# A change to a kernel

A Trainium2 kernel in raw Bass. Each change is traced through the code before it is run; then its result is given, and at the end why.

## The inputs

The reference program's inputs, by name, type and shape:

~~~text
x: float32 [16, 112, 256]
ctx_1024: float32 [16, 375, 256]
fside_BxSxS2_0: float32 [16, 112, 375]
mask_BxSxS2_ik1: int32 [16, 112, 375]
g_xattn: float32 [1]
g_ffn: float32 [1]
L0_xattn_wq_k: float32 [256, 256]
L0_xattn_wq_b: float32 [256]
L0_xattn_wk_k: float32 [256, 256]
L0_xattn_wk_b: float32 [256]
L0_xattn_wv_k: float32 [256, 256]
L0_xattn_wv_b: float32 [256]
L0_xattn_wo_k: float32 [256, 256]
L0_xattn_wo_b: float32 [256]
L0_ffn_norm_weight: float32 [256]
L0_ffn_router_w: float32 [8, 256]
L0_ffn_sw1: float32 [256, 1024]
L0_ffn_sb1: float32 [1024]
L0_ffn_sw2: float32 [1024, 256]
L0_ffn_sb2: float32 [256]
L0_ffn_ew1: float32 [8, 256, 1024]
L0_ffn_eb1: float32 [8, 1024]
L0_ffn_ew2: float32 [8, 1024, 256]
L0_ffn_eb2: float32 [8, 256]
~~~

## The kernel

This version passes the check below. Parts that the changes do not touch are left out, as marked.

~~~python
from contextlib import ExitStack
import concourse.bass as bass
from concourse import mybir
F32, F16, I32 = mybir.dt.float32, mybir.dt.float16, mybir.dt.int32
ALU = mybir.AluOpType
ACT = mybir.ActivationFunctionType
AX = mybir.AxisListType
P = 128
B, S, D = 16, 112, 256
S2, H = 375, 16
DH = D // H
T = B * S
NT = T // P
# ... lines 14 to 16 left out
ND = D // P
E, F = 8, 1024
NF = F // P
W2_CUTS = 4
TILE = 256
ST = T // TILE
RT = (2 * T + E * (TILE - 1)) // TILE
ZEROS = B - 4
# ... lines 25 to 33 stand in the diff
LEAD = 4
QB = 4
QC = B // QB
Q_TILES = [range(-(-c * QB * S // P), -(-(c + 1) * QB * S // P)) for c in range(QC)]
FIRST, OTHERS = slice(0, Q_TILES[0].stop), slice(Q_TILES[0].stop, NT)
W_ORDER = (1, 0, 2, 3)
HI, LO = 0, 1
PASSES = ((HI, HI), (HI, LO), (LO, HI))
QUAD = 4
ORDER = [h + d for h in range(0, H, 2 * QUAD) for d in (0, 2, 4, 6, 1, 3, 5, 7)]
SLOT = 64
STACK = 3 * DH
# ... lines 46 to 52 stand in the diff
DOUBLES = NT // 2
PJ_FROM = 11
def flamingo_block(nc, x, ctx, gp, mask, g_xattn, g_ffn, wq, bq, wk, bk, wv, bv, wo, bo, nw, router,
                   sw1, sb1, sw2, sb2, ew1, eb1, ew2, eb2, out):
    x_rows = x.rearrange("b s d -> (b s) d")
# ... lines 58 to 65 stand in the diff
        def sem(name):
            return st.enter_context(nc.semaphore(name))
        x_sb = sb("x_sb", [P, NT, D], F32)
        xnT = sb("xnT", [P, 2, ND, T], F16)
        oT = xnT
        x2T = xnT
# ... lines 72 to 78 stand in the diff
        qb = qb_words.bitcast(F16).rearrange("p (a j e t) -> p a j e t", a=2, j=H // 2, e=2)
# ... lines 80 to 86 stand in the diff
        kst_all = sb("kst", [P, H * S2], F16)
        kst = kst_all[:, :].rearrange("p (a j k) -> p a j k", a=2, j=H // 2)
        kT = sb("kT", [P, 2, ND, S2], F16)
        ctx_in = sb("ctx_in", [KP, 2, KC, D], F32)
        ctx_pair = sb("ctx_pair", [KP, 2, KC, D], F16)
        ctxT = sb("ctxT", [P, 2, ND, S2P], F16)
        mask_in = sb("mask_in", [S, 2, S2], I32)
# ... lines 94 to 98 left out
        XT = 2 * ND * TILE
        xT = probs_all[:, :].bitcast(F16)[:, 0:2 * XT]
# ... lines 101 to 106 left out
        wpair = sb("wpair", [P, 4, 2, ND, D], F16)
# ... lines 108 to 111 left out
        bv_high = sb("bv_high", [BV_ROWS[1] + 1, D], F16)
        bv_rows = sb("bv_rows", [P, D], F16)
        bv_ones = sb("bv_ones", [P, P], F16)
        bo_bc = sb("bo_bc", [P, D], F32)
        nw_bc = sb("nw_bc", [P, D], F32)
        b1 = sb("b1", [P, NF, E + 1], F32)
# ... lines 118 to 120 left out
        routerT = sb("routerT", [P, 2, ND, E], F16)
        gates = sb("gates", [P, 2], F32)
        ident = sb("ident", [P, P], F32)
        ident16 = sb("ident16", [P, P], F16)
        tri = sb("tri", [P, P], F16)
        ones16 = sb("ones16", [P, P], F16)
# ... lines 127 to 129 left out
        rt = sb("rt", [P, 6, NT, E], F32)
        order = sb("order", [P, E], F32)
        before = sb("before", [P, 2, NTP + NT, E], F32)
        top = sb("top", [P, 10, NT], F32)
        count16 = sb("count16", [P, 3, NT, E], F16)
        est = sb("est", [P, 6, E + E], F32)
# ... lines 136 to 144 stand in the diff
        wstage = w2s[:, :, :].rearrange("p (n c) d -> p n c d", n=4)
        b1_in = w1s[0:E + 1, 0]
        w1 = sb("w1", [P, 2, 2, ND, F], F16)
        w2 = sb("w2", [P, 2, 2, NF, D], F16)
        PAD = 2 * DH
        values_pad = [w[0:KP, 1].rearrange("p a n c -> p (a n c)").bitcast(F32)[:, 0:KC * (H + 1) * PAD].rearrange(
            "p (c n) -> p c n", c=KC) for w in (w1, w2)]
# ... lines 152 to 158 stand in the diff
        in_x, in_w = [sem(f"in_x{n}") for n in range(QC)], [sem(f"in_wa{n}") for n in range(4)]
        in_small, in_bias = sem("in_small"), sem("in_bias")
        in_ctx = [sem(f"in_ctx{p}") for p in range(2)]
        in_mask = [sem(f"in_mask{p}") for p in range(2)]
        in_gp = [sem(f"in_gp{p}") for p in range(2)]
        consts = sem("consts")
        dve_step, act_step = sem("dve_step"), sem("act_step")
        dve_ask, act_ask, act_gave = sem("dve_ask"), sem("act_ask"), sem("act_gave")
# ... lines 167 to 188 left out
        z_done = sem("z_done")
        gap_zero, pad_zero, sent_zero, sum_zero = sem("gap_zero"), sem("pad_zero"), sem("sent_zero"), sem("sum_zero")
        cnt_made, rank_mm, slot_made, tiles_made, scattered = (
            sem("cnt_made"), sem("rank_mm"), sem("slot_made"), sem("tiles_made"), sem("scattered"))
        in_w1, in_w2 = sem("in_w1"), sem("in_w2")
        in_b2 = sem("in_b2")
        sb2_added = sem("sb2_added")
        sw_hi, sw_lo = sem("sw_hi"), sem("sw_lo")
        w1_hi, w1_lo, w2_hi, w2_lo = sem("w1_hi"), sem("w1_lo"), sem("w2_hi"), sem("w2_lo")
        xT_in, words_sent = sem("xT_in"), sem("words_sent")
# ... lines 199 to 206 stand in the diff
            return ps[0:rows, n, 0:cols]
        POOL_HEADS = (2, 6, 8, 12)
        NPOOL, NDVE = len(POOL_HEADS), H - len(POOL_HEADS)
        def by_pool(n):
            return sum(m <= n for m in POOL_HEADS)
        def by_dve(n):
# ... lines 213 to 216 left out
        def turned_ctx(k, at):
            return ps[:, at, 0:KC * P].bitcast(F16).rearrange("p (a c n) -> p a c n", a=2, c=KC)
# ... lines 219 to 221 left out
        def _(sp):
            w_of = (wq, wk, wv, wo)
            def load_x(n):
                tiles = slice(Q_TILES[n].start, Q_TILES[n].stop)
                rows = slice(tiles.start * P, tiles.stop * P)
                sp.dma_start(x_sb[:, tiles], x_rows[rows].rearrange("(i p) d -> p i d", p=P)).then_inc(in_x[n], 16)
            def load_attention_weights(n):
                sp.dma_start(wstage[:, n], w_of[n].rearrange("(c p) n -> p c n", p=P)).then_inc(in_w[n], 16)
            def load_context(b, p):
                sp.dma_start(ctx_in[:, p], ctx[bass.ds(b, 1)].rearrange("a (c p) d -> p (a c) d", p=KP)).then_inc(in_ctx[p], 16)
            def load_mask(b, p):
                sp.dma_start(mask_in[:, p], mask[bass.ds(b, 1)].rearrange("a q k -> q (a k)")).then_inc(in_mask[p], 16)
            def load_group_prob(b, p):
                sp.dma_start(gp_in[:, p], gp[bass.ds(b, 1)].rearrange("a q k -> q (a k)")).then_inc(in_gp[p], 16)
# ... lines 236 to 261 left out
            def store_keys(b, m):
                high, low = sp.compute_val(7 * b + 1 + KEYS0 + m), sp.compute_val(2 * b + 1 + m)
                rows = k_scratch[bass.ds(b, 1), m * H // ND:(m + 1) * H // ND].rearrange("a h (d n) k -> (a h d) n k", n=3)
                sp.wait_ge(in_x[0], 16)
                sp.wait_ge(prep_act, high)
                sp.dma_start(rows[:, 0:2], kT[:, HI, m].unsqueeze(1).to_broadcast([P, 2, S2])).then_inc(k_out[m], 16)
                sp.wait_ge(in_x[0], 16)
                sp.wait_ge(prep_lo, low)
                sp.dma_start(rows[:, 2], kT[:, LO, m]).then_inc(k_out[m], 16)
            def stack_keys(b, p, m):
                stored = sp.compute_val(32 * b + 32)
                sp.wait_ge(in_x[0], 16)
                sp.wait_ge(k_out[m], stored)
                heads = k_scratch[bass.ds(b, 1), m * H // ND:(m + 1) * H // ND].rearrange("a h r k -> (a h) r k")
                for par in range(2):
                    lo, pairs = par * SLOT, slice(m * H // 2 // ND, (m + 1) * H // 2 // ND)
# ... lines 278 to 287 left out
            def store_queries(c):
                cols = slice(c * QB * S, (c + 1) * QB * S)
                for m in range(ND):
                    rows = q_scratch[m * H // ND:(m + 1) * H // ND, :, cols].rearrange("h (d n) t -> (h d) n t", n=3)
                    sp.wait_ge(q_hi, ND * c + m + 1)
                    sp.dma_start(rows[:, 0:3:2], qT[:, HI, m, cols].unsqueeze(1).to_broadcast([P, 2, QB * S])).then_inc(q_out[c], 16)
                    sp.wait_ge(q_lo, ND * c + m + 1)
                    sp.dma_start(rows[:, 1], qT[:, LO, m, cols]).then_inc(q_out[c], 16)
            def load_queries(b, p):
                for par in range(2):
                    sp.dma_start(qb[par * SLOT:par * SLOT + STACK, p, :, par, 0:S],
                                 q_scratch[:, :, bass.ds(b * S, S)].rearrange("(j e) r t -> e r j t", e=2)[par]).then_inc(q_in[p], 16)
            store_queries(0)
            for m in range(ND):
                store_keys(0, m)
            sp.wait_ge(gap_zero, 2)
            sp.wait_ge(q_out[0], 64)
            load_queries(0, 0)
            for m in range(ND):
                stack_keys(0, 0, m)
# ... lines 308 to 314 stand in the diff
                sp.wait_ge(ctx_lo, next_t)
                load_context(t + 2, p)
            def next_mask(t, p):
                next_t = sp.compute_val(t + 1)
                sp.wait_ge(in_x[0], 16)
                sp.wait_ge(neg_made, next_t)
                load_mask(t + 2, p)
            def step(t, p, more=True):
                if not (isinstance(t, int) and t == 0):
                    turned, used, scored = sp.compute_val(7 * t + 1 + GP), sp.compute_val(NPOOL * t), sp.compute_val(H * t)
# ... lines 325 to 364 left out
            sp.wait_ge(w2_lo, 1)
            load_up(0)
            load_down(0)
            sp.wait_ge(av_made, H // QUAD * B + AT_FREE)
            sp.dma_start(b2_bc, eb2.partition_broadcast(P)).then_inc(in_b2, 16)
            load_up(1)
# ... lines 371 to 385 stand in the diff
                first = end
                if e + 2 < E:
                    load_up(e + 2)
                end = sp.value_load(tile_of[0:1, e + 1:e + 2], min_val=e + 1, max_val=RT)
                with sp.Fori(first, end) as r:
                    used, landed, named = sp.compute_val(NF * r + NF * (ST + 1)), sp.compute_val(16 * r + 32), sp.compute_val(2 * r + 1)
                    sp.wait_ge(in_x[0], 16)
                    sp.wait_ge(h_mm, used)
                    sp.wait_ge(in_x[0], 16)
# ... lines 395 to 401 stand in the diff
            turned, sent = sp.compute_val(end * 16 + 32), sp.compute_val(end * 16 + 16)
            sp.wait_ge(in_x[0], 16)
            sp.wait_ge(xT_in, turned)
            sp.wait_ge(in_x[0], 16)
            sp.wait_ge(words_sent, sent)
# ... lines 407 to 421 stand in the diff
            pool.wait_ge(consts, 1)
            pool.affine_select(out=ident[:, :], in_=ident[:, :], compare_op=ALU.not_equal, fill=1.0,
                               base=0, pattern=[[-1, P]], channel_multiplier=1).then_inc(consts, 1)
            pool.wait_ge(consts, 2)
            pool.tensor_copy(ident16[:, :], ident[:, :]).then_inc(consts, 1)
            pool.memset(ones16[:, :], 1.0).then_inc(consts, 1)
# ... lines 428 to 441 left out
            def make_neg(b, p, n):
                loaded = pool.compute_val(16 * n)
                pool.wait_ge(consts, 4)
                pool.wait_ge(in_mask[p], loaded)
                pool.tensor_scalar(neg[:, p], mask_in[:, p], 1.0e9, -1.0e9, ALU.mult, ALU.add).then_inc(neg_made, 1)
            def context_high(b, p, n, turned, chunks):
                loaded = pool.compute_val(16 * n)
# ... lines 449 to 453 left out
            def context_low(b, p):
                now = pool.compute_val(KC * b + KC)
                pool.wait_ge(consts, 4)
                pool.wait_ge(ctx_hi, now)
                pool.tensor_tensor(ctx_pair[:, LO], ctx_in[:, p], ctx_pair[:, HI], ALU.subtract).then_inc(ctx_lo, 1)
            context_high(0, 0, 1, None, slice(0, KC))
            context_low(0, 0)
            make_neg(0, 0, 1)
            context_high(1, 1, 1, 2 + CTX1, slice(0, KC))
            context_low(1, 1)
# ... lines 464 to 470 stand in the diff
                               base=0, pattern=[[-1, P]], channel_multiplier=1).then_inc(consts, 1)
            for e in range(E):
# ... lines 473 to 480 stand in the diff
                if loaded is not None:
                    loaded = pool.compute_val(16 * loaded)
                    pool.wait_ge(in_gp[p], loaded)
                pool.wait_ge(exp_made, now)
                pool.tensor_tensor(probs[:, n % PROBS], probs[:, n % PROBS], gp_in[:, p], ALU.mult).then_inc(gp_times, 1)
            def spread_inverse(t):
                now = pool.compute_val(t + 1)
                pool.wait_ge(consts, 4)
                pool.wait_ge(ri_made, now)
                if not (isinstance(t, int) and t == 0):
                    turned = pool.compute_val(t)
                    pool.wait_ge(rT_mm, turned)
                pool.tensor_copy(rrow[:, :, :], rinv[:, :].unsqueeze(2).to_broadcast([S, H, DH])).then_inc(rr_made, 1)
            def split_out(t):
                read, now = pool.compute_val(t + 1 + O_FREE), pool.compute_val(t + 1)
                cols = bass.ds(t * S, S)
# ... lines 497 to 503 left out
            def step(t, p, own, ahead, more=True, last=False, first=False):
                if more:
                    turned = pool.compute_val(7 * t + 8 + CTX1)
                for k, n in enumerate(POOL_HEADS):
# ... lines 508 to 510 left out
                    if k == 0 and not last:
                        done = pool.compute_val(H * t + SC_FREE)
# ... lines 513 to 515 left out
                    if k == 1 and more:
                        context_high(t + 2, p, own + 1, turned, slice(0, KC))
# ... lines 518 to 525 left out
            def add_out_bias(n):
# ... lines 527 to 529 left out
                if n * BIAS_TILES < NT:
                    tiles = slice(n * BIAS_TILES, min((n + 1) * BIAS_TILES, NT))
                    pool.tensor_tensor(x_sb[:, tiles], x_sb[:, tiles],
                                       bo_bc[:, :].unsqueeze(1).to_broadcast([P, tiles.stop - tiles.start, D]), ALU.add).then_inc(resid, 1)
            def split_shared(n):
# ... lines 535 to 541 left out
                if first:
                    cut = (slice(k // ND, k // ND + 1), slice(k % ND * F // ND, (k % ND + 1) * F // ND))
                    high, low, of = w1[:, 0, HI, cut[0], cut[1]], w1[:, 0, LO, cut[0], cut[1]], w1s[:, cut[0], cut[1]]
                else:
                    cut = slice(k * NF // W_CUTS, (k + 1) * NF // W_CUTS)
# ... lines 547 to 563 left out
            def split_down(n, p):
                pool.wait_ge(in_w2, 16 * n + 16)
                for k in range(W2_CUTS):
                    cut = slice(k * NF // W2_CUTS, (k + 1) * NF // W2_CUTS)
# ... lines 568 to 570 left out
            pool.wait_ge(in_small, 16 * SMALLS)
            for i in range(NT):
                if i == 3:
                    spread_inverse(B - 1)
                if i == 2 * (H - PJ_FROM) - 2:
                    split_out(B - 1)
# ... lines 577 to 583 stand in the diff
            pool.wait_ge(z_done, 16 * ZEROS)
            for i in range(NT):
                for j in range(2):
                    n = 2 * i + j
# ... lines 588 to 594 stand in the diff
            for e in range(E):
                first = pool.value_load(tile_of[0:1, e:e + 1], min_val=e, max_val=RT)
                end = pool.value_load(tile_of[0:1, e + 1:e + 2], min_val=e + 1, max_val=RT)
                if e + 1 < E:
                    summed = pool.compute_val(2 * first + 2 * ST)
# ... lines 600 to 612 stand in the diff
                act.wait_ge(in_w[n], 16)
                act.activation(wpair[:, n, HI], wstage[:, n], ACT.Copy, scale=0.25 if n == 0 else 1.0).then_inc(w_hi, 1)
            def turned_high(tiles):
                for i in tiles:
                    act.wait_ge(xn_T, i + 1)
                    act.activation(xnT[:, HI, :, i * P:(i + 1) * P], bank(i % 4, P, D).rearrange("p (c t) -> p c t", c=ND),
# ... lines 619 to 657 left out
            act.wait_ge(dve_ask, 1)
            act.activation(nrm[:, 1, FIRST], nrm[:, 0, FIRST], ACT.Sqrt).then_inc(act_gave, 1)
            weights_high(W_ORDER[1])
            act.wait_ge(small_T, 1)
            act.activation(bcol[:, 0:2], bank(PR[0], P, 4)[:, 0:2], ACT.Copy, scale=0.25).then_inc(small_out, 1)
# ... lines 663 to 668 left out
            act.wait_ge(dve_ask, 2)
            act.activation(nrm[:, 1, OTHERS], nrm[:, 0, OTHERS], ACT.Sqrt).then_inc(act_gave, 1)
# ... lines 671 to 688 left out
            act.activation(b1[:, :, :], bank(PT[0], P, NF * (E + 1)).rearrange("p (f e) -> p f e", f=NF), ACT.Copy).then_inc(small_out, 1)
            act.activation(routerT[:, HI], bank(PT[1], P, ND * E).rearrange("p (c e) -> p c e", c=ND), ACT.Copy).then_inc(small_out, 1)
            act.activation(gates[:, :], gates[:, :], ACT.Tanh).then_inc(act_gave, 1)
# ... lines 692 to 696 left out
            def step(t, p, first=False, t_next=True, t_after=True):
                act.wait_ge(rr_made, t + 1)
                for n in range(H):
                    act.wait_ge(sc_read, 16 * t + n + 1 + SC_FREE)
                    act.activation(probs[:, n % PROBS], probs[:, n % PROBS], ACT.Exp, bias=negmax[:, p, n:n + 1], scale=-1.0,
# ... lines 702 to 721 left out
            def center(tiles):
                for i in tiles:
                    act.wait_ge(x2_mean, i + 1)
                    act.activation(xn2[i], x_sb[:, i], ACT.Identity, bias=mv[:, i, 0:1], scale=-1.0).then_inc(n2_centered, 1)
            def normal_high(i):
                act.wait_ge(n2_made, i + 1)
                act.activation(xpair[:, i, 0:D], xn2[i], ACT.Copy, scale=nrm[:, 2, i:i + 1]).then_inc(n2_hi[0], 1)
            def turned(j):
                act.wait_ge(n2_T, 2 * j + 2)
                act.activation(x2T[:, :, :, 2 * j * P:2 * (j + 1) * P].rearrange("p a c t -> p (a c) t"),
                               ps[:, j % 4].bitcast(F16).rearrange("p (c t) -> p c t", t=2 * P), ACT.Copy).then_inc(n2_Ts, 1)
# ... lines 733 to 736 left out
            act.wait_ge(dve_ask, 3)
            act.activation(nrm[:, 1], nrm[:, 0], ACT.Sqrt).then_inc(act_gave, 1)
# ... lines 739 to 748 left out
            def activate(i, e):
                for f in range(NF):
                    act.wait_ge(h_mm, NF * i + (f | 1) + 1)
                    act.activation(hid32[:, f], ps[:, f // 2 % 4, f % 2 * TILE:(f % 2 + 1) * TILE], ACT.Relu,
                                   bias=b1[:, f, e:e + 1]).then_inc(h_relu, 1)
                    if f % 2 == 1:
                        two = slice(f - 1, f + 1)
# ... lines 756 to 765 stand in the diff
            end = act.value_load(tile_of[0:1, 0:1], min_val=0, max_val=RT)
            for e in range(E):
                first = end
                if e + 1 < E:
                    split_high(e + 2, e % 2)
                end = act.value_load(tile_of[0:1, e + 1:e + 2], min_val=e + 1, max_val=RT)
                with act.Fori(first, end) as r:
                    activate(r + ST, e)
        @block.tensor
        def _(pe):
# ... lines 776 to 778 left out
            def turn_x(tiles):
                for i in tiles:
# ... lines 781 to 931 left out
            for f in range(NF):
# ... lines 933 to 939 left out
            def project(i):
                made = -(-(i + 1) * P // S)
                pe.wait_ge(oT_hi, made)
                pe.wait_ge(oT_lo, made)
# ... lines 944 to 1016 left out
            def turn_normal(i):
# ... lines 1018 to 1021 left out
                to = ps[:, i // 2 % 4].bitcast(F16).rearrange("p (c t) -> p c t", t=2 * P)
                for c in range(2 * ND):
                    mm = pe.transpose(to[:, c, i % 2 * P:(i % 2 + 1) * P], xpair[:, i, c * P:(c + 1) * P], ident16[:, :])
                mm.then_inc(n2_T, 1)
            def hidden(p, rows, columns=range(NF)):
                for f in columns:
                    parts = [(w, a, k) for k in range(ND) for w, a in PASSES]
                    for j, (w, a, k) in enumerate(parts):
                        mm = pe.matmul(ps[:, f // 2 % 4, f % 2 * TILE:(f % 2 + 1) * TILE], w1[:, p, w, k, f * P:(f + 1) * P],
                                       rows(a, k), start=(j == 0), stop=(j == len(parts) - 1))
                    mm.then_inc(h_mm, 1)
            def shared_rows(i):
                return lambda a, k: x2T[:, a, k, bass.ds(i * TILE, TILE)]
# ... lines 1035 to 1043 left out
            hidden(0, shared_rows(0), range(2, NF))
            def results(i, p):
                halves = range(TILE // P)
                for f in range(NF):
                    if f % 2 == 0:
                        pe.wait_ge(h_split, (NF // 2) * i + f // 2 + 1)
                    for a in halves:
                        if f == 0:
                            pe.wait_ge(y_made, 2 * i + a + 1)
                        for j, (u, w) in enumerate(PASSES):
                            mm = pe.matmul(ps[:, 4 + a, 0:D], hid[:, u, f, a * P:(a + 1) * P], w2[:, p, w, f],
                                           start=(f == 0 and j == 0), stop=(f == NF - 1 and j == 2))
                        if f == NF - 1:
# ... lines 1057 to 1070 left out
            with pe.Fori(1, ST - 1) as i:
                shared_tile(i)
            shared_tile(ST - 1)
            pe.wait_ge(tiles_made, 1)
            for e in range(E):
# ... lines 1076 to 1079 left out
                with pe.Fori(first, end) as r:
                    at = [pe.compute_val((r & 1) * XT + j * TILE) for j in range(2 * ND)]
                    turned = pe.compute_val(16 * r + 16)
                    pe.wait_ge(consts, 3)
                    pe.wait_ge(xT_in, turned)
                    hidden(p, lambda a, k: xT[:, bass.ds(at[a * ND + k], TILE)])
                    pe.wait_ge(w2_lo, 1 + W2_CUTS * (e + 1))
                    results(r + ST, p)
        @block.vector
        def _(dve):
            steps = [0]
            def then(ins):
                steps[0] += 1
                ins.then_inc(dve_step, 1)
                dve.wait_ge(dve_step, steps[0])
            def inverse_root(gave, some):
                dve.wait_ge(act_gave, gave)
                then(dve.reciprocal(nrm[:, 3, some], nrm[:, 1, some]))
                then(dve.tensor_tensor(nrm[:, 3, some], nrm[:, 3, some], nrm[:, 0, some], ALU.mult))
                then(dve.tensor_tensor(nrm[:, 3, some], nrm[:, 3, some], nrm[:, 1, some], ALU.add))
                then(dve.tensor_scalar(nrm[:, 3, some], nrm[:, 3, some], 0.5, None, ALU.mult))
                then(dve.reciprocal(nrm[:, 2, some], nrm[:, 3, some]))
            def take_stats(tiles):
                for i in tiles:
                    last = dve.bn_stats(stats[:, i], x_sb[:, i])
                then(last)
                for i in tiles:
                    last = dve.bn_aggr(mv[:, i], stats[:, i])
                then(last)
            dve.wait_ge(in_x[0], 16)
            take_stats(Q_TILES[0])
            dve.tensor_scalar(nrm[:, 0, FIRST], mv[:, FIRST, 1], LN_EPS, None, ALU.add).then_inc(dve_ask, 1)
            def weights_low(n):
                dve.wait_ge(w_hi, W_ORDER.index(n) + 1)
                if n == 0:
                    dve.scalar_tensor_tensor(wpair[:, 0, LO], wstage[:, 0], 0.25, wpair[:, 0, HI], ALU.mult, ALU.subtract).then_inc(w_lo, 1)
                else:
                    dve.tensor_tensor(wpair[:, n, LO], wstage[:, n], wpair[:, n, HI], ALU.subtract).then_inc(w_lo, 1)
            def norm_x(tiles):
                for i in tiles:
                    if i >= NX:
                        dve.wait_ge(xn_T, i - NX + 1)
                    dve.tensor_scalar(xn[:, i % NX], x_sb[:, i], mv[:, i, 0:1], nrm[:, 2, i:i + 1], ALU.subtract, ALU.mult).then_inc(xn_made, 1)
            def turned_low(tiles):
                for i in tiles:
                    dve.wait_ge(xn_hi, i + 1)
                    cols = slice(i * P, (i + 1) * P)
                    dve.tensor_tensor(xnT[:, LO, :, cols], bank(i % 4, P, D).rearrange("p (c t) -> p c t", c=ND),
                                      xnT[:, HI, :, cols], ALU.subtract).then_inc(xn_lo, 1)
            def queries_low(c):
                for m in range(ND):
                    dve.wait_ge(q_hi, ND * c + m + 1)
                    cols = slice(c * QB * S, (c + 1) * QB * S)
                    dve.scalar_tensor_tensor(qT[:, LO, m, cols], bank(OB[m], P, QB * S), bcol[:, m:m + 1], qT[:, HI, m, cols],
                                             ALU.add, ALU.subtract).then_inc(q_lo, 1)
            def keys_low(b, m, p):
                dve.wait_ge(prep_act, 7 * b + 1 + KEYS0 + m)
                dve.scalar_tensor_tensor(kT[:, LO, m], bank(prep_bank(p, KEYS0 + m), P, S2), bcol[:, 2 + m:3 + m], kT[:, HI, m],
                                         ALU.add, ALU.subtract).then_inc(prep_lo, 1)
# ... lines 1139 to 1146 left out
            dve.tensor_scalar(nrm[:, 0, OTHERS], mv[:, OTHERS, 1], LN_EPS, None, ALU.add).then_inc(dve_ask, 1)
# ... lines 1148 to 1166 left out
            dve.wait_ge(act_gave, 3)
            dve.tensor_scalar(bo_bc[:, :], bo_bc[:, :], gates[:, 0:1], None, ALU.mult).then_inc(bo_made, 1)
# ... lines 1169 to 1172 left out
            def mask_scores(t, n, p):
                if n == 0:
                    dve.wait_ge(neg_made, t + 1)
                head = dve.compute_val(16 * t + n + 1)
# ... lines 1177 to 1179 left out
                dve.tensor_tensor_reduce(probs[:, n % PROBS], bank(SC[n % 2], S, S2), neg[:, p], -1.0, BIG, ALU.add, ALU.min,
                                         negmax[:, p, n:n + 1]).then_inc(sc_read, 1)
            def weigh(t, n, p):
# ... lines 1183 to 1189 left out
                dve.tensor_tensor(probsT[:, n % AT], bank(PT[n % 2], KP, KC * S).rearrange("p (c q) -> p c q", c=KC),
                                  gpT[:, p], ALU.mult).then_inc(pt_read, 1)
# ... lines 1192 to 1196 left out
            def divide(t, p):
# ... lines 1198 to 1201 left out
                dve.tensor_tensor(o32[:, :, :], bank(OB[p], P, ND * S).rearrange("p (c q) -> p c q", c=ND), rT[:, :, :],
                                  ALU.mult).then_inc(o_read, 1)
            for n in range(LEAD):
                mask_scores(0, n, 0)
            def tile_stats(i):
                dve.wait_ge(x2_made, i + 1)
                dve.bn_stats(stats[:, i], x_sb[:, i]).then_inc(x2_stats, 1)
# ... lines 1209 to 1211 left out
            def take_projection(i):
# ... lines 1213 to 1215 left out
                dve.scalar_tensor_tensor(x_sb[:, i], bank(PJ[i % 3], P, D), gates[:, 0:1], x_sb[:, i], ALU.mult, ALU.add).then_inc(x2_made, 1)
# ... lines 1217 to 1245 left out
            def negative_root():
                dve.wait_ge(x2_mean, NT)
                then(dve.tensor_scalar(nrm[:, 4], mv[:, :, 1], LN_EPS, 0.25 * RMS_EPS, ALU.add, ALU.mult))
                dve.scalar_tensor_tensor(nrm[:, 0], mv[:, :, 1], 0.25, nrm[:, 4], ALU.mult, ALU.add).then_inc(dve_ask, 1)
                dve.wait_ge(act_gave, 4)
                then(dve.reciprocal(nrm[:, 3], nrm[:, 1]))
                then(dve.tensor_tensor(nrm[:, 3], nrm[:, 3], nrm[:, 0], ALU.mult))
                then(dve.scalar_tensor_tensor(nrm[:, 3], nrm[:, 3], -1.0, nrm[:, 1], ALU.mult, ALU.subtract))
# ... lines 1254 to 1260 left out
            def normal_high(i):
                dve.wait_ge(n2_made, i + 1)
                dve.tensor_scalar(xpair[:, i, 0:D], xn2[i], nrm[:, 2, i:i + 1], None, ALU.mult).then_inc(n2_hi[1], 1)
            def normal_low(i):
                dve.wait_ge(n2_hi[i % 2], i // 2 + 1)
                dve.scalar_tensor_tensor(xpair[:, i, D:2 * D], xn2[i], nrm[:, 2, i:i + 1], xpair[:, i, 0:D],
                                         ALU.mult, ALU.subtract).then_inc(n2_lo, 1)
# ... lines 1268 to 1273 left out
            def spread(col):
                return col.unsqueeze(2).to_broadcast([P, NT, E])
            def choose(src, n):
                then(dve.tensor_reduce(top[:, n], src, AX.X, ALU.max))
                then(dve.tensor_tensor(rt[:, 3], src, spread(top[:, n]), ALU.is_equal))
                then(dve.tensor_tensor(rt[:, 3], rt[:, 3], order[:, :].unsqueeze(1).to_broadcast([P, NT, E]), ALU.mult))
                then(dve.tensor_reduce(top[:, 2 + n], rt[:, 3], AX.X, ALU.max))
                then(dve.tensor_tensor(rt[:, n], rt[:, 3], spread(top[:, 2 + n]), ALU.is_equal))
            def running(buf, n, pad, steps):
                for k in range(steps):
                    src, to = buf(k % 2), buf((k + 1) % 2)
# ... lines 1285 to 1291 stand in the diff
                choose(rt[:, 2], 1)
            def count_pairs():
                then(dve.tensor_tensor(before[:, 0, NTP:NTP + NT], rt[:, 0], rt[:, 1], ALU.add))
                then(dve.tensor_copy(count16[:, 0], before[:, 0, NTP:NTP + NT]))
                running(lambda k: before[:, k], NT, NTP, 4)
# ... lines 1297 to 1302 stand in the diff
                then(dve.tensor_scalar(est_i[:, 1, :], est_i[:, 0, :], TILE.bit_length() - 1, None, ALU.arith_shift_right))
                then(dve.tensor_copy(est[:, 0, E:2 * E], est_i[:, 1, :]))
                running(lambda k: est[:, k], E, E, 3)
                dve.tensor_copy(tile_of[:, 0:E + 1], est[:, 1, E - 1:2 * E]).then_inc(tiles_made, 1)
                then(dve.tensor_scalar(est[:, 4, 0:E], est[:, 1, E - 1:2 * E - 1], float(TILE), None, ALU.mult))
                then(dve.tensor_tensor(rt[:, 4], bank(PR[1], P, NT * E).rearrange("p (i e) -> p i e", e=E),
                                       est[:, 4, 0:E].unsqueeze(1).to_broadcast([P, NT, E]), ALU.add))
# ... lines 1310 to 1316 stand in the diff
                    two = slice(2 * g, 2 * g + 2)
                    dve.wait_ge(h_hi, (NF // 2) * i + g + 1)
                    dve.tensor_tensor(hid[:, LO, two], hid32[:, two], hid[:, HI, two], ALU.subtract).then_inc(h_split, 1)
            def split_up_low(n, p):
                dve.wait_ge(w1_hi, n + 1)
                dve.tensor_tensor(w1[:, p, LO], w1s[:, :, :], w1[:, p, HI], ALU.subtract).then_inc(w1_lo, 1)
            def add_shared(i):
                two = bass.ds(2 * i, 2)
                dve.tensor_tensor(x_sb[:, two], x_sb[:, two], sb2_bc[:, :].unsqueeze(1).to_broadcast([P, 2, D]), ALU.add).then_inc(sb2_added, 1)
                dve.wait_ge(sb2_added, i + 1)
                for a in range(TILE // P):
                    dve.wait_ge(y_mm, 2 * i + a + 1)
                    row = bass.ds(2 * i + a, 1)
                    dve.scalar_tensor_tensor(x_sb[:, row].rearrange("p a d -> p (a d)"), ps[:, 4 + a, 0:D], gates[:, 1:2],
                                             x_sb[:, row].rearrange("p a d -> p (a d)"), ALU.mult, ALU.add).then_inc(y_made, 1)
            def weigh_pairs():
                dve.wait_ge(act_gave, 5)
                then(dve.tensor_scalar(top[:, 6:8], top[:, 6:8], 1.0, None, ALU.add))
                then(dve.reciprocal(top[:, 6:8], top[:, 6:8]))
                then(dve.tensor_tensor(top[:, 8], top[:, 6], top[:, 7], ALU.add))
# ... lines 1337 to 1343 stand in the diff
            split_hidden(0, range(1, 2))
            choose_second()
            split_hidden(0, range(2, 3))
            count_pairs()
# ... lines 1348 to 1359 stand in the diff
            dve.wait_ge(z_done, 16 * ZEROS)
            dve.wait_ge(in_b2, 16)
            dve.wait_ge(tiles_made, 1)
            end = dve.value_load(tile_of[0:1, 0:1], min_val=0, max_val=RT)
            for e in range(E):
                first = end
                if e + 1 < E:
                    split_up_low(e + 2, e % 2)
                end = dve.value_load(tile_of[0:1, e + 1:e + 2], min_val=e + 1, max_val=RT)
                with dve.Fori(first, end) as r:
# ... lines 1370 to 1386 stand in the diff
        'L0_ffn_ew1', 'L0_ffn_eb1', 'L0_ffn_ew2', 'L0_ffn_eb2']
_OUTS = [((B, S, D), 'float32')]
def kernel(**inputs):
    import numpy as _np
    import concourse.bacc as _bacc
    from concourse import mybir as _mybir
# ... lines 1393 to 1395 left out
    for name in _INS:
        a = _np.ascontiguousarray(inputs[name])
        arrays[f"in_{name}_dram"] = a
        args.append(nc.dram_tensor(f"in_{name}_dram", a.shape, _mybir.dt.from_np(a.dtype), kind="ExternalInput").ap())
    for i, (shape, dtype) in enumerate(_OUTS):
        dt = _mybir.dt.from_np(_np.dtype(dtype))
        args.append(nc.dram_tensor(f"out_{i}_dram", shape, dt, kind="ExternalOutput").ap())
# ... lines 1403 to 1406 left out
~~~

## The check

Each version is built for the chip and then run in the instruction-level simulator with its race detector on. The run must end, and the outputs must be finite and agree with the reference within bounds. A version can fail by a data race, a semaphore race, a deadlock, NaN or inf, wrong values, a read of memory that it has not written, or a refusal by the build. The simulator fills memory that was never written with NaN and refuses most reads of bytes that still belong to an earlier tile. The race detector takes semaphore waits and drains, with what follows from them, as order. Queue order serves between TensorE's matmuls and transposes, except in the row-tile case below; on another engine it does not order a compute instruction's write after an earlier compute instruction's read, whatever the distance. It also counts as data races, when nothing orders them, two engines on one PSUM bank and 32-partition quadrant, reads included; two matmuls from different row tiles of one tiling mode into one bank and quadrant; and two Pool instructions in which different Q7 cores both read or both write the same 16 partitions, the cores being counted from each operand's start partition. A wait on an engine's compute instruction covers its earlier compute instructions. Most reads of SBUF or PSUM bytes last written under another tensor's name are refused, padding included.

## Change 1, to the kernel above

~~~diff
--- before.py
+++ after.py
@@ -25,9 +25,10 @@
 ZT = -(-(RT + 2) // ZEROS)
 ROWS = ZT * ZEROS * TILE
 assert ROWS >= (RT + 2) * TILE
-RW = 2 * D + 4
-YPAD = 4
-YROWS = YPAD + 2 * T
+WORDS = 4
+RW = 2 * D + 2 * WORDS
+YPAD = TILE
+YROWS = YPAD + T
 SMALLS = 10
 PROBS = 8
 BIAS_TILES = 2
@@ -46,7 +47,7 @@
 PAIR = SLOT + STACK
 AT = 2 * QUAD
 S2P = KC * P
-BACK = 2
+OUT_PARTS = 2
 LN_EPS, RMS_EPS = 1e-5, 1e-8
 BIG = 3.0e38
 BURST = 7
@@ -58,8 +59,9 @@
     out_rows = out.rearrange("b s d -> (b s) d")
     k_scratch = nc.dram_tensor("k_scratch", (B, H, STACK, S2), F16, kind="Internal").ap()
     q_scratch = nc.dram_tensor("q_scratch", (H, STACK, T), F16, kind="Internal").ap()
-    x_sent = nc.dram_tensor("x_sent", (ROWS, RW), F16, kind="Internal").ap()
-    y_back = nc.dram_tensor("y_back", (YROWS, D), F32, kind="Internal").ap()
+    x_sent = nc.dram_tensor("x_sent", (ROWS, RW // 2), I32, kind="Internal").ap()
+    x_halves, x_words = x_sent.bitcast(F16), x_sent.bitcast(F32)
+    y_sum = nc.dram_tensor("y_sum", (YROWS, D), F32, kind="Internal").ap()
     with ExitStack() as st:
         def sb(name, shape, dt):
             return st.enter_context(nc.sbuf_tensor(name, shape, dt))
@@ -72,7 +74,8 @@
         qT_all = sb("qT", [P, max(2 * ND * T, NT * RW)], F16)
         qT = qT_all[:, 0:2 * ND * T].rearrange("p (a b t) -> p a b t", a=2, b=ND)
         xpair = qT_all[:, 0:NT * RW].rearrange("p (i c) -> p i c", i=NT)
-        xwords = qT_all[:, 0:NT * RW].bitcast(F32).rearrange("p (i c) -> p i c", i=NT)[:, :, D:D + 2]
+        xrows = qT_all[:, 0:NT * RW].bitcast(I32).rearrange("p (i c) -> p i c", i=NT)
+        xwords = qT_all[:, 0:NT * RW].bitcast(F32).rearrange("p (i c) -> p i c", i=NT)[:, :, D:D + WORDS]
         arena = sb("arena", [P, H // 2 * T // 2], F32)
         QW = 2 * H * P // 2
         qb_words = arena[:, 0:QW]
@@ -80,7 +83,6 @@
         probsT = arena[0:KP, QW:QW + AT * KC * S].rearrange("p (n c q) -> p n c q", n=AT, c=KC)
         hid32 = arena[:, 0:NF * TILE].rearrange("p (f n) -> p f n", f=NF)
         hid = arena[:, NF * TILE:2 * NF * TILE].bitcast(F16).rearrange("p (a f n) -> p a f n", a=2, f=NF)
-        back = arena[:, 0:NT * 2 * D].rearrange("p (i c d) -> p i c d", i=NT, c=2)
         ARENA, XN2 = H // 2 * T // 2, H // 2 * T // 2 - 9 * D
         assert XN2 >= QW + AT * KC * S and (NT - 9) * D <= QW
         xn2 = [arena[:, at:at + D] for at in ((XN2 + i * D) % ARENA for i in range(NT))]
@@ -136,9 +138,10 @@
         est_i = sb("est_i", [P, 2, E], I32)
         tile_of = sb("tile_of", [P, E + 2], I32)
         token_row = sb("token_row", [P, NT], I32)
-        words_in = sb("words_in", [P, TILE // P, RW - 2 * D], F16)
-        words = words_in[:, :, :].bitcast(F32)
+        words = sb("words", [P, TILE // P, WORDS], F32)
         dest = sb("dest", [P, TILE // P], I32)
+        pad_row = sb("pad_row", [P, TILE // P], I32)
+        share = sb("share", [P, 3, TILE // P], F32)
         slots = sb("slots", [P, 2, NT], I32)
         w1s = sb("w1s", [P, ND, F], F32)
         w2s = sb("w2s", [P, NF, D], F32)
@@ -152,7 +155,7 @@
         xn = w1[:, 0].rearrange("p a c f -> p (a c f)").bitcast(F32).rearrange("p (i d) -> p i d", d=D)
         NX = 2 * ND * F // 2 // D
         y_sb = sb("y_sb", [P, TILE // P, D], F32)
-        zero = y_sb[:, :, :].rearrange("p a d -> p (a d)").bitcast(F16)
+        zero = y_sb[:, :, :].rearrange("p a d -> p (a d)").bitcast(I32)
         ps = st.enter_context(nc.psum_tensor("ps", [P, 8, 512], F32))
         SC, PT, OB, PR = (0, 1), (2, 3), (4, 5), (6, 7)
         PJ = (4, 6, 7)
@@ -199,8 +202,7 @@
         h_mm, h_relu, h_hi, h_split = sem("h_mm"), sem("h_relu"), sem("h_hi"), sem("h_split")
         y_mm, y_made, y_out = sem("y_mm"), sem("y_made"), sem("y_out")
         word_made, dest_cmp = sem("word_made"), sem("dest_cmp")
-        back_in = [sem(f"back_in{n}") for n in range(NT // BACK)]
-        mixed, out_done = sem("mixed"), sem("out_done")
+        y_scaled, share_made, sum_in, out_done = sem("y_scaled"), sem("share_made"), sem("sum_in"), sem("out_done")
         block = st.enter_context(nc.Block())
         SC_FREE, PROBS_FREE, PT_FREE, AT_FREE, O_FREE, Y_FREE = 2, PROBS, 2, 2, 2, 16 * TILE // P
         def bank(n, rows, cols):
@@ -308,7 +310,7 @@
             sp.wait_ge(sent_zero, 1)
             def send_zeros(t):
                 sp.dma_start(x_sent[bass.ds(t * ZT * TILE, ZT * TILE)].rearrange("(a p) c -> p a c", p=P),
-                             zero[:, 0:RW].unsqueeze(1).to_broadcast([P, ZT * TILE // P, RW])).then_inc(z_done, 16)
+                             zero[:, 0:RW // 2].unsqueeze(1).to_broadcast([P, ZT * TILE // P, RW // 2])).then_inc(z_done, 16)
             def next_context(t, p):
                 next_t = sp.compute_val(t + 1)
                 sp.wait_ge(in_x[0], 16)
@@ -371,15 +373,17 @@
             def load_turned(r):
                 to = sp.compute_val((r & 1) * XT)
                 sp.dma_start_transpose(xT[:, bass.ds(to, XT)].rearrange("p (k n) -> p k n", n=TILE),
-                                       x_sent[bass.ds(r * TILE, TILE), 0:2 * D]).then_inc(xT_in, 16)
+                                       x_halves[bass.ds(r * TILE, TILE), 0:2 * D]).then_inc(xT_in, 16)
             def load_words(r):
-                sp.dma_start(words_in[:, :, :], x_sent[bass.ds(r * TILE, TILE), 2 * D:RW].rearrange("(a p) c -> p a c", p=P)).then_inc(words_sent, 16)
+                sp.dma_start(words[:, :, :], x_words[bass.ds(r * TILE, TILE), D:RW // 2].rearrange("(a p) c -> p a c", p=P)).then_inc(words_sent, 16)
             sp.wait_ge(scattered, 16 * 2 * NT)
             load_turned(0)
             load_words(0)
             sp.wait_ge(xT_in, 16)
             load_turned(1)
             load_down(1)
+            sp.wait_ge(y_made, 2 * ST + 2)
+            sp.dma_start(y_sum[YPAD:YROWS].rearrange("(i p) d -> p i d", p=P), x_sb[:, :, :]).then_inc(sum_in, 16)
             sp.wait_ge(tiles_made, 1)
             end = sp.value_load(tile_of[0:1, 0:1], min_val=0, max_val=RT)
             for e in range(E):
@@ -395,7 +399,7 @@
                     sp.wait_ge(xT_in, landed)
                     load_turned(r + 2)
                     sp.wait_ge(in_x[0], 16)
-                    sp.wait_ge(dest_cmp, named)
+                    sp.wait_ge(share_made, named)
                     load_words(r + 1)
                 if e + 2 < E:
                     load_down(e + 2)
@@ -407,15 +411,11 @@
             done = sp.compute_val(end * Y_FREE + Y_FREE)
             sp.wait_ge(in_x[0], 16)
             sp.wait_ge(y_out, done)
-            for n in range(NT // BACK):
-                sp.dma_start(back[:, n * BACK:(n + 1) * BACK].rearrange("p i c d -> p i (c d)"),
-                             y_back[YPAD + n * BACK * 2 * P:YPAD + (n + 1) * BACK * 2 * P].rearrange("(i p c) d -> p i (c d)", p=P, c=2)
-                             ).then_inc(back_in[n], 16)
-            for n in range(NT // BACK):
-                sp.wait_ge(mixed, (n + 1) * BACK)
-                rows, tiles = slice(n * BACK * P, (n + 1) * BACK * P), slice(n * BACK, (n + 1) * BACK)
-                sp.dma_start(out_rows[rows].rearrange("(i p) d -> p i d", p=P), x_sb[:, tiles]).then_inc(out_done, 16)
-            sp.wait_ge(out_done, 16 * NT // BACK)
+            rows = T // OUT_PARTS
+            for n in range(OUT_PARTS):
+                sp.dma_start(out_rows[n * rows:(n + 1) * rows].rearrange("(p r) d -> p (r d)", p=P),
+                             y_sum[YPAD + n * rows:YPAD + (n + 1) * rows].rearrange("(p r) d -> p (r d)", p=P)).then_inc(out_done, 16)
+            sp.wait_ge(out_done, 16 * OUT_PARTS)
         @block.gpsimd
         def _(pool):
             pool.memset(ident[:, :], 0.0).then_inc(consts, 1)
@@ -464,7 +464,7 @@
             pool.memset(zero, 0.0).then_inc(sent_zero, 1)
             pool.wait_ge(sent_zero, 1)
             for a in range(TILE // P):
-                pool.dma_start(y_back[2 * a:2 * a + 2], y_sb[0:2, 0]).then_inc(y_out, 16)
+                pool.dma_start(y_sum[2 * a:2 * a + 2], y_sb[0:2, 0]).then_inc(y_out, 16)
             pool.memset(tri[:, :], 0.0).then_inc(consts, 1)
             pool.wait_ge(consts, 5)
             pool.affine_select(out=tri[:, :], in_=tri[:, :], compare_op=ALU.is_ge, fill=1.0,
@@ -473,8 +473,9 @@
                 pool.memset(order[:, e:e + 1], float(E - e)).then_inc(sum_zero, 1)
             pool.memset(before[:, :, :, :], 0.0).then_inc(sum_zero, 1)
             pool.memset(est[:, :, :], 0.0).then_inc(sum_zero, 1)
-            pool.iota(token_row[:, :], [[2 * P, NT]], base=YPAD, channel_multiplier=2).then_inc(sum_zero, 1)
-            pool.wait_ge(sum_zero, E + 3)
+            pool.iota(token_row[:, :], [[P, NT]], base=YPAD, channel_multiplier=1).then_inc(sum_zero, 1)
+            pool.iota(pad_row[:, :], [[P, TILE // P]], base=0, channel_multiplier=1).then_inc(sum_zero, 1)
+            pool.wait_ge(sum_zero, E + 4)
             def times_group_prob(t, n, p, loaded=None):
                 now = pool.compute_val(H * t + n + 1)
                 pool.wait_ge(consts, 4)
@@ -577,7 +578,7 @@
                 pool.wait_ge(n2_centered, i + 1)
                 pool.tensor_tensor(xn2[i], xn2[i], nw_bc[:, :], ALU.mult).then_inc(n2_made, 1)
             pool.tensor_copy(xwords[:, :, 0], token_row[:, :]).then_inc(word_made, 1)
-            pool.wait_ge(word_made, 2)
+            pool.wait_ge(word_made, 3)
             pool.wait_ge(n2_hi[0], DOUBLES)
             pool.wait_ge(n2_lo, NT)
             pool.wait_ge(slot_made, 1)
@@ -588,7 +589,7 @@
                     if n % BURST == 0 and n > 0:
                         pool.wait_ge(h_split, NF // 2 * (n // BURST + 2))
                     pool.indirect_dma_start(x_sent[:, :], bass.IndirectOffsetOnAxis(ap=slots[:, j, i:i + 1], axis=0),
-                                            xpair[:, i], None).then_inc(scattered, 16)
+                                            xrows[:, i], None).then_inc(scattered, 16)
             pool.wait_ge(h_split, NF // 2 * (ST - 2))
             split_down(1, 1)
             pool.wait_ge(tiles_made, 1)
@@ -600,13 +601,15 @@
                     pool.wait_ge(consts, 4)
                     pool.wait_ge(y_mm, summed)
                     split_down(e + 2, e % 2)
+                if e == 0:
+                    pool.wait_ge(sum_in, 16)
                 with pool.Fori(first, end) as r:
-                    made = pool.compute_val(2 * r + 2 * ST + 4)
+                    made = pool.compute_val(2 * r + 2)
                     pool.wait_ge(consts, 4)
-                    pool.wait_ge(y_made, made)
+                    pool.wait_ge(y_scaled, made)
                     for a in range(TILE // P):
-                        pool.indirect_dma_start(y_back[:, :], bass.IndirectOffsetOnAxis(ap=dest[:, a:a + 1], axis=0),
-                                                y_sb[:, a], None).then_inc(y_out, 16)
+                        pool.indirect_dma_start(y_sum[:, :], bass.IndirectOffsetOnAxis(ap=dest[:, a:a + 1], axis=0),
+                                                y_sb[:, a], None, compute_op=ALU.add).then_inc(y_out, 16)
         @block.scalar
         def _(act):
             def weights_high(n):
@@ -756,10 +759,10 @@
                         act.wait_ge(h_relu, NF * i + f + 1)
                         act.activation(hid[:, HI, two], hid32[:, two], ACT.Copy).then_inc(h_hi, 1)
             activate(0, E)
+            act.wait_ge(dve_ask, 4)
+            act.activation(top[:, 6:8], top[:, 6:8], ACT.Exp, scale=-1.0).then_inc(act_gave, 1)
             split_high(1, 1)
             activate(1, E)
-            act.wait_ge(dve_ask, 4)
-            act.activation(top[:, 6:8], top[:, 6:8], ACT.Exp, scale=-1.0).then_inc(act_gave, 1)
             with act.Fori(2, ST) as i:
                 activate(i, E)
             act.wait_ge(tiles_made, 1)
@@ -1285,7 +1288,7 @@
                     then(dve.tensor_tensor(to[:, pad:pad + n], src[:, pad:pad + n], src[:, pad - 2 ** k:pad - 2 ** k + n], ALU.add))
             def choose_first():
                 dve.wait_ge(rl_mm, NT)
-                dve.wait_ge(sum_zero, E + 3)
+                dve.wait_ge(sum_zero, E + 4)
                 choose(logit, 0)
                 then(dve.scalar_tensor_tensor(rt[:, 2], rt[:, 0], -BIG, logit, ALU.mult, ALU.add))
             def choose_second():
@@ -1297,6 +1300,7 @@
                 then(dve.tensor_copy(count16[:, 1], before[:, 0, NTP - 1:NTP - 1 + NT]))
                 dve.tensor_copy(count16[:, 2, 0], before[:, 0, NTP + NT - 1]).then_inc(cnt_made, 1)
                 dve.tensor_copy(xwords[:, :, 1], top[:, 2]).then_inc(word_made, 1)
+                dve.tensor_copy(top[:, 6:8], top[:, 0:2]).then_inc(dve_ask, 1)
             def place_pairs():
                 dve.wait_ge(rank_mm, 2)
                 then(dve.tensor_scalar(est_i[:, 0, :], ps[:, PR[1], NT * E:(NT + 1) * E], 1.0, float(TILE - 1), ALU.max, ALU.add))
@@ -1310,7 +1314,6 @@
                 then(dve.tensor_tensor(rt[:, 2:4], rt[:, 0:2], rt[:, 4].unsqueeze(1).to_broadcast([P, 2, NT, E]), ALU.mult))
                 then(dve.tensor_reduce(top[:, 4:6], rt[:, 2:4], AX.X, ALU.add))
                 dve.tensor_copy(slots[:, :, :], top[:, 4:6]).then_inc(slot_made, 1)
-                dve.tensor_copy(top[:, 6:8], top[:, 0:2]).then_inc(dve_ask, 1)
             dve.sem_inc(y_made, 2)
             def split_hidden(i, pairs=range(NF // 2)):
                 for g in pairs:
@@ -1337,7 +1340,8 @@
                 then(dve.tensor_scalar(top[:, 8], top[:, 8], 1e-6, None, ALU.add))
                 then(dve.reciprocal(top[:, 9], top[:, 8]))
                 then(dve.tensor_scalar(top[:, 9], top[:, 9], gates[:, 1:2], None, ALU.mult))
-                then(dve.tensor_tensor(top[:, 6:8], top[:, 6:8], top[:, 9].unsqueeze(1).to_broadcast([P, 2, NT]), ALU.mult))
+                dve.tensor_tensor(xwords[:, :, 2:4], top[:, 6:8].rearrange("p c i -> p i c"),
+                                  top[:, 9].unsqueeze(2).to_broadcast([P, NT, 2]), ALU.mult).then_inc(word_made, 1)
             then(dve.tensor_scalar(sb2_bc[:, :], sb2_bc[:, :], gates[:, 1:2], None, ALU.mult))
             split_hidden(0, range(1))
             choose_first()
@@ -1348,12 +1352,13 @@
             split_hidden(0, range(3, NF // 2))
             add_shared(0)
             place_pairs()
-            split_hidden(1)
+            split_hidden(1, range(1))
+            weigh_pairs()
+            split_hidden(1, range(1, NF // 2))
             add_shared(1)
             split_up_low(1, 1)
             split_hidden(2)
             add_shared(2)
-            weigh_pairs()
             with dve.Fori(3, ST) as i:
                 split_hidden(i)
                 add_shared(i)
@@ -1370,17 +1375,19 @@
                     split_hidden(r + ST)
                     dve.wait_ge(words_sent, 16 * r + 16)
                     dve.wait_ge(y_out, r * Y_FREE + Y_FREE)
-                    dve.scalar_tensor_tensor(dest[:, :], words[:, :, 1], float(E - e), words[:, :, 0], ALU.not_equal, ALU.add).then_inc(dest_cmp, 1)
-                    dve.wait_ge(dest_cmp, 2 * r + 1)
-                    dve.tensor_scalar(dest[:, 1:2], dest[:, 1:2], 2.0, None, ALU.max).then_inc(dest_cmp, 1)
+                    dve.tensor_tensor(dest[:, :], words[:, :, 0], pad_row[:, :], ALU.max).then_inc(dest_cmp, 1)
+                    dve.scalar_tensor_tensor(share[:, 0], words[:, :, 1], float(E - e), words[:, :, 2], ALU.is_equal, ALU.mult)
+                    dve.scalar_tensor_tensor(share[:, 1], words[:, :, 1], float(E - e), words[:, :, 3], ALU.not_equal, ALU.mult).then_inc(share_made, 1)
+                    dve.wait_ge(share_made, 2 * r + 1)
+                    dve.tensor_tensor(share[:, 2], share[:, 0], share[:, 1], ALU.add).then_inc(share_made, 1)
                     for a in range(TILE // P):
                         dve.wait_ge(y_mm, 2 * r + 2 * ST + a + 1)
                         dve.tensor_tensor(y_sb[:, a], ps[:, 4 + a, 0:D], b2_bc[:, e], ALU.add).then_inc(y_made, 1)
-            for i in range(NT):
-                if i % BACK == 0:
-                    dve.wait_ge(back_in[i // BACK], 16)
-                then(dve.scalar_tensor_tensor(x_sb[:, i], back[:, i, 0], top[:, 6, i:i + 1], x_sb[:, i], ALU.mult, ALU.add))
-                dve.scalar_tensor_tensor(x_sb[:, i], back[:, i, 1], top[:, 7, i:i + 1], x_sb[:, i], ALU.mult, ALU.add).then_inc(mixed, 1)
+                    for a in range(TILE // P):
+                        if a == 0:
+                            dve.wait_ge(share_made, 2 * r + 2)
+                        dve.wait_ge(y_made, 2 * r + 2 * ST + a + 3)
+                        dve.tensor_scalar(y_sb[:, a], y_sb[:, a], share[:, 2, a:a + 1], None, ALU.mult).then_inc(y_scaled, 1)
 _INS = ['x', 'ctx_1024', 'fside_BxSxS2_0', 'mask_BxSxS2_ik1', 'g_xattn', 'g_ffn', 'L0_xattn_wq_k', 'L0_xattn_wq_b',
         'L0_xattn_wk_k', 'L0_xattn_wk_b', 'L0_xattn_wv_k', 'L0_xattn_wv_b', 'L0_xattn_wo_k', 'L0_xattn_wo_b',
         'L0_ffn_norm_weight', 'L0_ffn_router_w', 'L0_ffn_sw1', 'L0_ffn_sb1', 'L0_ffn_sw2', 'L0_ffn_sb2',
~~~

### Trace

1. Hunks in order.
 - Constants: `WORDS = 4`, `RW` 516 to 520, `YPAD` 4 to 256, `YROWS = YPAD + T`, `BACK` out, `OUT_PARTS` in.
 - DRAM: `x_sent` becomes I32 with F16 and F32 views; `y_back` becomes `y_sum`.
 - SBUF views: `xrows`, `xwords` of four words; `back` removed.
 - SBUF tensors: `words`, `pad_row`, `share`; `zero` viewed as I32.
 - Semaphores: `back_in`, `mixed` out; `y_scaled`, `share_made`, `sum_in` in.
 - SP: zeros, transposes and words through the new views; `x_sb` copied to `y_sum`; `load_words` gated by `share_made`; output copied DRAM to DRAM.
 - Pool: priming into `y_sum`, two iotas, `sum_zero` at E + 4, `word_made` at 3, scatter of `xrows`, accumulating result scatter.
 - ACT: the Exp moves ahead of `split_high(1, 1)`.
 - DVE: the dve_ask copy moves to `count_pairs`; `weigh_pairs` writes `xwords` earlier; the expert loop computes `dest`, `share` and scaled `y_sb`; final mix removed.

2. Shapes. T = 1792, NT = 14, ST = 7, RT = 5624 // 256 = 21, ROWS = 2 * 12 * 256 = 6144. A sent row is 520 halves, or 260 words; `xwords` takes words 256 to 259 and `xpair` halves 0 to 511. `zero` has 512 I32 and 260 are read. `qT` grows from 7224 to 7280 halves, 112 bytes per partition; the rest is tens of bytes. These bounds close.

3. Are all four words written before the scatter? Word 0 is Pool's `token_row` copy, word 1 is DVE's in `count_pairs`, words 2 and 3 are the last instruction of `weigh_pairs`. Each increments `word_made` once, and Pool has `pool.wait_ge(word_made, 3)`. The product has shape [P, 14, 2] on all operands. Empty slots remain zero from `send_zeros`, and `pool.wait_ge(z_done, 16 * ZEROS)` precedes the scatter.

4. Does moving the Exp form a cycle? `dve_ask` counts FIRST 1, OTHERS 2, `negative_root` 3, `count_pairs` 4. ACT waits for 4 after `activate(0, E)`. DVE reaches `count_pairs` after `split_hidden(0, range(2, 3))`, which asks only for `h_hi` of `activate(0, E)`. Exp then gives `act_gave` 5, after two Sqrts, Tanh and the third Sqrt. `weigh_pairs` waits for 5 and stands behind pair 0 of `split_hidden(1)`, whose ACT work comes after Exp. No printed wait runs backwards. The bytes `top[:, 6:8]` go DVE, ACT, DVE through these two semaphores, so they are ordered.

5. Can the new SP wait block? `y_made` starts at 2 through `sem_inc` and gains 2 per shared tile: 2 + 14 = 16 = `2 * ST + 2`. `load_down(0)` is issued before the wait, so Pool's `split_down(1, 1)` still gets its data. Loads postponed behind it are those of expert e + 2, used inside the expert phase. The copy writes `y_sum[256:2048]`, and Pool waits `sum_in` 16 before the first expert loop. That closes.

6. Expert loop, r = 0. DVE waits `words_sent` 16 and `y_out` 32; the priming DMAs supply 2 * 16 = 32. It makes `dest`, `share[:, 0]` and `share[:, 1]`, and waits `share_made` 1, which covers the earlier two. The sum makes `share_made` 2. `y_made` becomes 17 and 18, and the waits are `2 * 7 + 3` = 17 and 18. `y_scaled` becomes 2 and Pool waits for 2. For r = 5: `share_made` 11 then 12, `y_made` 27 and 28, `y_scaled` 12, `y_out` 192. At r = 20, the largest index: `share_made` 41, `y_scaled` 42, `y_out` 672.

7. Could `load_words(r + 1)` overwrite `words` early? SP waits `share_made` 2r + 1, raised by the last reader of `words`; `dest` and `share[:, 0]` are earlier on DVE. Could `share[:, 2]` or `dest` be rewritten under a reader? The next trip waits `y_out` for both result DMAs, which follow `y_scaled`. Could `share[:, 0]` be rewritten while the sum reads it? `dve.wait_ge(share_made, 2 * r + 2)` precedes the end of the trip. All ordered.

8. Do accumulates overlap? The Trainium skill, in DMA: Bandwidth & Descriptors, requires unique indices in one accumulating DMA and a semaphore wait between accesses to the same bytes. One expert meets a token once; token rows are 256 to 2047; padding goes to `pad_row` = 128a + p, different for every p and a. So indices within a tile are unique across both DMAs. Tiles are separated by DVE's `y_out` wait before `y_scaled`. Pool is the engine that page gives for accumulation. No lost addition there.

9. Who writes the padding rows before they are accumulated onto? The accumulate reads its destination. For an empty slot `words[:, :, 0]` is 0, so `dest` is `pad_row`, anywhere in 0 to 255. The writers of `y_sum` are the `x_sb` copy, rows 256 to 2047, and the priming:
 `pool.dma_start(y_sum[2 * a:2 * a + 2], y_sb[0:2, 0])`
 For a = 0 and 1 this writes rows 0 to 3. Rows 4 to 255 have no printed writer, and the unprinted stretches after the `y_sum` declaration are not evidence of one. The priming was enough when rows were only overwritten; with `compute_op=ALU.add` the old contents matter.

10. Are such rows certain to be met? 3584 pairs over 8 experts would need every count to be a nonzero multiple of 256 to leave no empty slot. Otherwise each partly filled tile has padding at its high slots. A count with remainder 100 leaves slots 100 to 255 empty: a = 0 with p 100 to 127 aims at rows 100 to 127, and a = 1 at rows 128 to 255. The share there is (0 != E - e) * 0 = 0 and `y_sb` becomes 0. The addition is NaN + 0 = NaN in `y_sum` rows above 3.

11. Does the NaN reach the output? The last DMAs read from `YPAD + n * rows`, rows 256 to 1151 and 1152 to 2047, each 128 partitions by 7 rows. Padding rows are not read, and each token row starts from `x_sb`. The final values are therefore finite and the sum is right: shared result plus two weighted expert results. The NaN occurs on the way, from a read of DRAM that was never written.

12. End of the kernel. `done = end * 32 + 32` covers all accumulates and the priming. The `x_sb` copy is covered through Pool's `sum_in` wait. `out_done` reaches 32 = `16 * OUT_PARTS`. `sum_zero` is 8 + 1 + 1 + 1 + 1 = 12 = E + 4. No removed semaphore has a printed wait left.

13. Weighing. Waits, indices and arithmetic hold, and nothing printed suggests a race or deadlock. The one fault is step 9: accumulation onto rows 4 to 255 of `y_sum`, which hold the NaN fill. It is met at the first partly filled tile on every schedule. The forecast is a failure by NaN on the way, close kin to an unwritten read; the remaining doubt is whether a destination read inside an accumulating DMA is checked, since the output rows remain clean.

Verdict before the run: it produces NaN or inf (chance of passing: 40 in 100).

### Result

The version passed the check. It also gave the right result on a Trainium2 chip.

## Why change 1 passed

A near version read memory that it had not written, or went out of bounds:

~~~text
RuntimeError: Attempt to read data for sbuf tensor top (id: 50) accessed memory that's uninitialized
~~~

From that version to this one:

~~~diff
--- before.py
+++ after.py
@@ -1301,5 +1301,5 @@
                 dve.tensor_copy(count16[:, 2, 0], before[:, 0, NTP + NT - 1]).then_inc(cnt_made, 1)
                 dve.tensor_copy(xwords[:, :, 1], top[:, 2]).then_inc(word_made, 1)
-            dve.tensor_copy(top[:, 6:8], top[:, 0:2]).then_inc(dve_ask, 1)
+                dve.tensor_copy(top[:, 6:8], top[:, 0:2]).then_inc(dve_ask, 1)
             def place_pairs():
                 dve.wait_ge(rank_mm, 2)
~~~

The copy that feeds the early Exp is the place that could most easily break. `dve.tensor_copy(top[:, 6:8], top[:, 0:2])` reads two columns written only by `choose`, through `dve.tensor_reduce(top[:, n], src, AX.X, ALU.max)`.

Here the copy stands inside `count_pairs`. The calls run `choose_first()`, `choose_second()`, `count_pairs()`, so n = 0 and n = 1 are both done, and `then` waits on each reduce. ACT's Exp follows through `dve_ask` 4 and `weigh_pairs` through `act_gave` 5.

In the near version the line is one indent shallower. It is then issued while the Vector stream is being set out, before `choose_first()` is called. The message names `top` as uninitialized, which fits that read: `top[:, 0:2]` has no printed writer yet. The rule comes from the message and the stated check: no `tensor_copy` may read unwritten SBUF bytes.

The padding accumulation does not spoil the result. Each empty slot adds into `pad_row`, rows 0 to 255 of `y_sum`, while the last DMAs read from `YPAD` = 256 upward. Token rows begin as a copy of `x_sb`, and Pool waits for `sum_in` before accumulating. Rows 4 to 255 have no printed writer, yet the run passed.

The trace in hindsight. The forecast of step 13 went wrong. Step 9 is right that rows 4 to 255 of `y_sum` have no printed writer. Steps 10, 11 and 13 then took such a row to hold NaN and its read by an accumulating DMA to fail the check; the stated NaN fill and the stated rule on unwritten reads suggest this, but the run did not fail. The pass shows no refusal; whether the rows held NaN, or were not checked, no run shows. Step 11 already had one fact that counts: the output reads begin at `YPAD`, and no compute instruction reads `y_sum`. That a partly filled tile meets such rows on every schedule may stand; the failure that step 13 drew from it did not follow.

Step 4 followed the semaphores of the moved Exp and said the bytes of `top[:, 6:8]` were ordered. It did not ask who writes `top[:, 0:2]` before the copy. The printed `choose` and the call order answer that, and this is the near version's fault.

To carry over. When an instruction moves between nested helper functions, check by its indentation and the order of calls that every column it reads is written first. For accumulation into dump rows of a float32 DRAM tensor, as `y_sum` is here, follow whether any later read touches them before forecasting a failure.
